# First raw-Bass version of a two-layer cross-attention and FFN block: hand-placed semaphores on five engines, split-fp16 scores, ternary-weight FFN, token-modulated FFN

A Trainium2 kernel in raw Bass, reviewed for correctness before it was run.

## The reference

~~~python
import numpy as np
import jax
import jax.numpy as jnp
def _softmax(x, axis=-1):
    return jax.nn.softmax(x, axis=axis)
def _gelu(x):
    return jax.nn.gelu(x, approximate=True)
def _silu(x):
    return jax.nn.silu(x)
def _sigmoid(x):
    return jax.nn.sigmoid(x)
def _layernorm(x, axis=-1, eps=1e-05):
    m = jnp.mean(x, axis=axis, keepdims=True)
    v = jnp.var(x, axis=axis, keepdims=True)
    return (x - m) / jnp.sqrt(v + eps)
def _scatter_add(tgt, idx, src, axis=0):
    return tgt.at[idx].add(src)
def _segment_sum(src, seg, n):
    return jax.ops.segment_sum(src, seg, n)
kernel_name = 'mk_xattn_ffn_d2_seqx_r8_e1b8ba'
def setup_inputs(seed: int=0):
    np.random.seed(seed)
    _w = jnp.asarray
    def _rec_inputs():
        import jax
        import jax.numpy as jnp
        _rk = jax.random.key(seed)
        x = 7.22e-05 + 1 * jax.random.normal(jax.random.fold_in(_rk, 1), (8, 128, 128), jnp.float32)
        _lenS = 128 - jax.random.randint(jax.random.fold_in(_rk, 7), (8,), 0, max(1, 128 // 4) + 1, jnp.int32)
        _lenS2 = 120 - jax.random.randint(jax.random.fold_in(_rk, 8), (8,), 0, max(1, 120 // 4) + 1, jnp.int32)
        _ctx_1024P = jax.random.normal(jax.random.fold_in(_rk, 11), (8, 16, 128), jnp.float32)
        _ctx_1024c = jax.random.dirichlet(jax.random.fold_in(_rk, 511), 0.3 * jnp.ones((16,), jnp.float32), (8, 120))
        _ctx_1024t = jnp.einsum('bsk,bkd->bsd', _ctx_1024c, _ctx_1024P)
        _ctx_1024t = _ctx_1024t * jax.lax.rsqrt(jnp.mean(jnp.square(_ctx_1024t)) + 1e-12) * 0.953939
        ctx_1024 = 4.13588e-05 + 0.999923 * (_ctx_1024t + 0.3 * jax.random.normal(jax.random.fold_in(_rk, 611), (8, 120, 128), jnp.float32))
        return (x, ctx_1024)
    x, ctx_1024 = _rec_inputs()
    def _L0_xattn_setup():
        import jax, jax.numpy as jnp
        import numpy as np
        EMBED_DIM = 128
        NUM_HEADS = 16
        HEAD_DIM = EMBED_DIM // NUM_HEADS
        B, L = (4, 256)
        NEG_INF = jnp.float32(-1e+30)
        def _split_heads(x):
            b, l, _ = x.shape
            return x.reshape(b, l, NUM_HEADS, HEAD_DIM).transpose(0, 2, 1, 3)
        key = jax.random.key(seed)
        ks = jax.random.split(key, 11)
        s = 1.0 / np.sqrt(EMBED_DIM)
        d = {'query': jax.random.normal(ks[0], (B, L, EMBED_DIM), jnp.float32), 'key': jax.random.normal(ks[1], (B, L, EMBED_DIM), jnp.float32), 'value': jax.random.normal(ks[2], (B, L, EMBED_DIM), jnp.float32), 'Wq': jax.random.uniform(ks[3], (EMBED_DIM, EMBED_DIM), jnp.float32, -s, s), 'bq': jax.random.uniform(ks[4], (EMBED_DIM,), jnp.float32, -s, s), 'Wk': jax.random.uniform(ks[5], (EMBED_DIM, EMBED_DIM), jnp.float32, -s, s), 'bk': jax.random.uniform(ks[6], (EMBED_DIM,), jnp.float32, -s, s), 'Wv': jax.random.uniform(ks[7], (EMBED_DIM, EMBED_DIM), jnp.float32, -s, s), 'bv': jax.random.uniform(ks[8], (EMBED_DIM,), jnp.float32, -s, s), 'Wo': jax.random.uniform(ks[9], (EMBED_DIM, EMBED_DIM), jnp.float32, -s, s), 'bo': jax.random.uniform(ks[10], (EMBED_DIM,), jnp.float32, -s, s)}
        return d
    _L0_xattn_all = _L0_xattn_setup()
    _L0_xattn_in = {k: v for k, v in _L0_xattn_all.items() if k in ('Wq', 'bq', 'Wk', 'bk', 'Wv', 'bv', 'Wo', 'bo')}
    del _L0_xattn_all
    def _L0_ffn_setup():
        import jax, jax.numpy as jnp
        import numpy as np
        HIDDEN = 128
        INNER = 512
        def _weight_quant(w):
            scale = 1.0 / jnp.clip(jnp.mean(jnp.abs(w)), 1e-05)
            wq = jnp.clip(jnp.round(w * scale), -1.0, 1.0) / scale
            return w + jax.lax.stop_gradient(wq - w)
        def _act_quant(x):
            scale = 127.0 / jnp.clip(jnp.max(jnp.abs(x), axis=-1, keepdims=True), 1e-05)
            xq = jnp.clip(jnp.round(x * scale), -128.0, 127.0) / scale
            return x + jax.lax.stop_gradient(xq - x)
        def _bitlinear(x, w):
            return jnp.einsum('bsi,oi->bso', _act_quant(x), _weight_quant(w))
        key = jax.random.key(seed)
        k0, k1, k2, k3 = jax.random.split(key, 4)
        x = jax.random.normal(k0, (4, 256, HIDDEN), dtype=jnp.float32)
        w_gate = jax.random.normal(k1, (INNER, HIDDEN), dtype=jnp.float32) / np.sqrt(HIDDEN)
        w_up = jax.random.normal(k2, (INNER, HIDDEN), dtype=jnp.float32) / np.sqrt(HIDDEN)
        w_down = jax.random.normal(k3, (HIDDEN, INNER), dtype=jnp.float32) / np.sqrt(INNER)
        return {'x': x, 'w_gate': w_gate, 'w_up': w_up, 'w_down': w_down}
    _L0_ffn_all = _L0_ffn_setup()
    _L0_ffn_in = {k: v for k, v in _L0_ffn_all.items() if k in ('w_gate', 'w_up', 'w_down')}
    del _L0_ffn_all
    def _L1_xattn_setup():
        import jax, jax.numpy as jnp
        import numpy as np
        HIDDEN = 128
        NUM_HEADS = 16
        HEAD_DIM = HIDDEN // NUM_HEADS
        SCALE = 1.0 / float(np.sqrt(HEAD_DIM))
        key = jax.random.key(seed)
        ks = jax.random.split(key, 10)
        B, SQ, SKV = (2, 256, 512)
        init = 0.02
        return {'query_states': jax.random.normal(ks[0], (B, SQ, HIDDEN), dtype=jnp.float32), 'key_value_states': jax.random.normal(ks[1], (B, SKV, HIDDEN), dtype=jnp.float32), 'Wq': jax.random.normal(ks[2], (HIDDEN, HIDDEN), dtype=jnp.float32) * init, 'bq': jnp.zeros((HIDDEN,), dtype=jnp.float32), 'Wk': jax.random.normal(ks[3], (HIDDEN, HIDDEN), dtype=jnp.float32) * init, 'bk': jnp.zeros((HIDDEN,), dtype=jnp.float32), 'Wv': jax.random.normal(ks[4], (HIDDEN, HIDDEN), dtype=jnp.float32) * init, 'bv': jnp.zeros((HIDDEN,), dtype=jnp.float32), 'Wo': jax.random.normal(ks[5], (HIDDEN, HIDDEN), dtype=jnp.float32) * init, 'bo': jnp.zeros((HIDDEN,), dtype=jnp.float32)}
    _L1_xattn_all = _L1_xattn_setup()
    _L1_xattn_in = {k: v for k, v in _L1_xattn_all.items() if k in ('Wq', 'bq', 'Wk', 'bk', 'Wv', 'bv', 'Wo', 'bo')}
    del _L1_xattn_all
    def _L1_ffn_setup():
        import jax, jax.numpy as jnp
        import numpy as np
        LORA_DIM = 16
        LORA_TOKEN_INDEX = 1
        B, S, D, H = (4, 256, 128, 512)
        key = jax.random.key(seed)
        ks = jax.random.split(key, 6)
        x = jax.random.normal(ks[0], (B, S, D), dtype=jnp.float32)
        W1 = jax.random.normal(ks[1], (H, D), dtype=jnp.float32) * 0.02
        b1 = jnp.zeros((H,), dtype=jnp.float32)
        W2 = jax.random.normal(ks[2], (D, H), dtype=jnp.float32) * 0.02
        b2 = jnp.zeros((D,), dtype=jnp.float32)
        scale = jnp.asarray(0.001, dtype=jnp.float32)
        return {'x': x, 'W1': W1, 'b1': b1, 'W2': W2, 'b2': b2, 'scale': scale}
    _L1_ffn_all = _L1_ffn_setup()
    _L1_ffn_in = {k: v for k, v in _L1_ffn_all.items() if k in ('W1', 'b1', 'W2', 'b2', 'scale')}
    del _L1_ffn_all
    return {'x': x, 'ctx_1024': ctx_1024, 'L0_xattn_Wq': _L0_xattn_in['Wq'], 'L0_xattn_bq': _L0_xattn_in['bq'], 'L0_xattn_Wk': _L0_xattn_in['Wk'], 'L0_xattn_bk': _L0_xattn_in['bk'], 'L0_xattn_Wv': _L0_xattn_in['Wv'], 'L0_xattn_bv': _L0_xattn_in['bv'], 'L0_xattn_Wo': _L0_xattn_in['Wo'], 'L0_xattn_bo': _L0_xattn_in['bo'], 'L0_ffn_w_gate': _L0_ffn_in['w_gate'], 'L0_ffn_w_up': _L0_ffn_in['w_up'], 'L0_ffn_w_down': _L0_ffn_in['w_down'], 'L1_xattn_Wq': _L1_xattn_in['Wq'], 'L1_xattn_bq': _L1_xattn_in['bq'], 'L1_xattn_Wk': _L1_xattn_in['Wk'], 'L1_xattn_bk': _L1_xattn_in['bk'], 'L1_xattn_Wv': _L1_xattn_in['Wv'], 'L1_xattn_bv': _L1_xattn_in['bv'], 'L1_xattn_Wo': _L1_xattn_in['Wo'], 'L1_xattn_bo': _L1_xattn_in['bo'], 'L1_ffn_W1': _L1_ffn_in['W1'], 'L1_ffn_b1': _L1_ffn_in['b1'], 'L1_ffn_W2': _L1_ffn_in['W2'], 'L1_ffn_b2': _L1_ffn_in['b2'], 'L1_ffn_scale': _L1_ffn_in['scale']}
def reference(x, ctx_1024, L0_xattn_Wq, L0_xattn_bq, L0_xattn_Wk, L0_xattn_bk, L0_xattn_Wv, L0_xattn_bv, L0_xattn_Wo, L0_xattn_bo, L0_ffn_w_gate, L0_ffn_w_up, L0_ffn_w_down, L1_xattn_Wq, L1_xattn_bq, L1_xattn_Wk, L1_xattn_bk, L1_xattn_Wv, L1_xattn_bv, L1_xattn_Wo, L1_xattn_bo, L1_ffn_W1, L1_ffn_b1, L1_ffn_W2, L1_ffn_b2, L1_ffn_scale):
    import jax
    import jax.numpy as jnp
    def _L0_xattn_ref(query, key, value, Wq, bq, Wk, bk, Wv, bv, Wo, bo):
        import jax, jax.numpy as jnp
        import numpy as np
        EMBED_DIM = 128
        NUM_HEADS = 16
        HEAD_DIM = EMBED_DIM // NUM_HEADS
        B, L = (4, 256)
        NEG_INF = jnp.float32(-1e+30)
        def _split_heads(x):
            b, l, _ = x.shape
            return x.reshape(b, l, NUM_HEADS, HEAD_DIM).transpose(0, 2, 1, 3)
        q = _split_heads(query @ Wq.T + bq)
        k = _split_heads(key @ Wk.T + bk)
        v = _split_heads(value @ Wv.T + bv)
        scores = jnp.einsum('bhqd,bhkd->bhqk', q, k) / np.sqrt(HEAD_DIM)
        q_len, k_len = (query.shape[1], key.shape[1])
        causal = jnp.triu(jnp.ones((q_len, k_len), jnp.bool_), k=1)
        scores = jnp.where(causal[None, None], NEG_INF, scores)
        attn = jax.nn.softmax(scores, axis=-1)
        out = jnp.einsum('bhqk,bhkd->bhqd', attn, v)
        out = out.transpose(0, 2, 1, 3).reshape(query.shape[0], q_len, EMBED_DIM)
        return out @ Wo.T + bo
    def _L0_ffn_ref(x, w_gate, w_up, w_down):
        import jax, jax.numpy as jnp
        import numpy as np
        HIDDEN = 128
        INNER = 512
        def _weight_quant(w):
            scale = 1.0 / jnp.clip(jnp.mean(jnp.abs(w)), 1e-05)
            wq = jnp.clip(jnp.round(w * scale), -1.0, 1.0) / scale
            return w + jax.lax.stop_gradient(wq - w)
        def _act_quant(x):
            scale = 127.0 / jnp.clip(jnp.max(jnp.abs(x), axis=-1, keepdims=True), 1e-05)
            xq = jnp.clip(jnp.round(x * scale), -128.0, 127.0) / scale
            return x + jax.lax.stop_gradient(xq - x)
        def _bitlinear(x, w):
            return jnp.einsum('bsi,oi->bso', _act_quant(x), _weight_quant(w))
        gate = jax.nn.silu(_bitlinear(x, w_gate))
        up = _bitlinear(x, w_up)
        return _bitlinear(gate * up, w_down)
    def _L1_xattn_ref(query_states, key_value_states, Wq, bq, Wk, bk, Wv, bv, Wo, bo):
        import jax, jax.numpy as jnp
        import numpy as np
        HIDDEN = 128
        NUM_HEADS = 16
        HEAD_DIM = HIDDEN // NUM_HEADS
        SCALE = 1.0 / float(np.sqrt(HEAD_DIM))
        B, SQ, _ = query_states.shape
        _, SKV, _ = key_value_states.shape
        q = query_states @ Wq.T + bq
        k = key_value_states @ Wk.T + bk
        v = key_value_states @ Wv.T + bv
        q = q.reshape(B, SQ, NUM_HEADS, HEAD_DIM).transpose(0, 2, 1, 3) * SCALE
        k = k.reshape(B, SKV, NUM_HEADS, HEAD_DIM).transpose(0, 2, 1, 3)
        v = v.reshape(B, SKV, NUM_HEADS, HEAD_DIM).transpose(0, 2, 1, 3)
        scores = jnp.einsum('bhqd,bhkd->bhqk', q, k)
        attn = jax.nn.softmax(scores, axis=-1)
        ctx = jnp.einsum('bhqk,bhkd->bhqd', attn, v)
        ctx = ctx.transpose(0, 2, 1, 3).reshape(B, SQ, HIDDEN)
        return ctx @ Wo.T + bo
    def _L1_ffn_ref(x, W1, b1, W2, b2, scale):
        import jax, jax.numpy as jnp
        import numpy as np
        LORA_DIM = 16
        LORA_TOKEN_INDEX = 1
        B, S, D, H = (4, 256, 128, 512)
        Bx, Sx, Dx = x.shape
        Hx = W1.shape[0]
        lt = jax.lax.dynamic_slice_in_dim(x, LORA_TOKEN_INDEX, LORA_DIM, axis=1)
        even = lt[:, ::2, :]
        odd = lt[:, 1::2, :]
        m1 = (even[:, :4, :, None] * odd[:, :4, None, :]).reshape(Bx, Hx, Dx)
        m2 = (even[:, 4:, :, None] * odd[:, 4:, None, :]).reshape(Bx, Dx, Hx)
        h = jnp.einsum('bsd,hd->bsh', x, W1) + scale * jnp.einsum('bsd,bhd->bsh', x, m1) + b1
        h = jax.nn.gelu(h, approximate=False)
        out = jnp.einsum('bsh,oh->bso', h, W2) + scale * jnp.einsum('bsh,boh->bso', h, m2) + b2
        return out
    x = x + _L0_xattn_ref(_layernorm(x, axis=-1), ctx_1024, ctx_1024, L0_xattn_Wq, L0_xattn_bq, L0_xattn_Wk, L0_xattn_bk, L0_xattn_Wv, L0_xattn_bv, L0_xattn_Wo, L0_xattn_bo)
    x = x + _L0_ffn_ref(_layernorm(x, axis=-1), L0_ffn_w_gate, L0_ffn_w_up, L0_ffn_w_down)
    x = x + _L1_xattn_ref(_layernorm(x, axis=-1), ctx_1024, L1_xattn_Wq, L1_xattn_bq, L1_xattn_Wk, L1_xattn_bk, L1_xattn_Wv, L1_xattn_bv, L1_xattn_Wo, L1_xattn_bo)
    x = x + _L1_ffn_ref(_layernorm(x, axis=-1), L1_ffn_W1, L1_ffn_b1, L1_ffn_W2, L1_ffn_b2, L1_ffn_scale)
    return x
_drawn_inputs = setup_inputs
def setup_inputs(seed=0):
    import zlib
    import numpy as np
    out = dict(_drawn_inputs(seed))
    spreads = {'L1_xattn_bq': (0.0, 2.0),
     'L1_xattn_bk': (0.0, 2.0),
     'L1_xattn_bv': (0.0, 0.373),
     'L1_xattn_bo': (0.0, 0.1),
     'L1_ffn_b1': (0.0, 0.348),
     'L1_ffn_b2': (0.0, 0.1)}
    factors = {'L0_xattn_bq': 24.888, 'L0_xattn_bk': 64.0, 'L1_xattn_Wq': 8.0, 'L1_xattn_Wk': 8.0}
    for name, (base, spread) in spreads.items():
        noise = np.random.default_rng([zlib.crc32(name.encode()), seed]).standard_normal(out[name].shape)
        drawn = base * np.exp(spread * noise) if base else spread * noise
        out[name] = jnp.asarray(drawn.astype(out[name].dtype))
    for name, factor in factors.items():
        out[name] = (out[name] * factor).astype(out[name].dtype)
    return out
~~~

## The kernel

A first version; none has passed the check yet.

The kernel keeps all eight batches in SBUF and software-pipelines both attention layers over the five engines, with hand-counted semaphores and all eight PSUM banks in use. Scores come from one fp16 contraction per head group. Each head has 32 rows holding q and k as high and low halves, plus two rows that carry the negated row maximum, so the second pass gives transposed, already shifted scores for the exponential. A block-diagonal copy of K, built by DMA, lets four heads share one 128-row contraction. FFN0 runs on exact bf16 integers after magic-number rounding. FFN1 folds the token outer products into per-batch weights.

~~~python
from contextlib import ExitStack
import numpy as np
import concourse.bass as bass
from concourse import mybir
ALU = mybir.AluOpType
ACT = mybir.ActivationFunctionType
AX = mybir.AxisListType
F32 = mybir.dt.float32
F16 = mybir.dt.float16
BF16 = mybir.dt.bfloat16
B, S, D = 8, 128, 128
KK = 120
H, HD = 16, 8
L = 2
R = 32
G = H * R // 128
PER = H // G
LG = L * G
VW = HD + 1
INNER = 512
NC = INNER // 128
SCALE = 1.0 / float(np.sqrt(HD))
EPS = 1e-5
ROUND = 1.5 * 2.0 ** 23
TINY = 1e-5
QMAX = 127.0
ODD, EVEN = 2, 1
NP = 8
PAIR_ROWS = 32
W_KV, W_Q, W_O = 0, 512, 768
BI_KV, BI_Q, BI_O, BI_2, BI_S = 0, 512, 768, 1024, 1152
BI_N = 1153
def build(nc, x_in, ctx_t, w_att, w_ffn0, w_ffn1, bias_row, b1_col, id32, id16, idbf, mask_a, mask_b, out):
    with ExitStack() as ctx:
        def sb(name, shape, dt=F32):
            return ctx.enter_context(nc.sbuf_tensor(name, shape, dt))
        def ps(name, shape, dt=F32):
            return ctx.enter_context(nc.psum_tensor(name, shape, dt))
        def sem(name):
            return ctx.enter_context(nc.semaphore(name))
        x = sb("x", [128, B, D])
        xb = sb("xb", [128, B, D])
        ctxt = sb("ctxt", [128, B * KK])
        watt = sb("watt", [128, 1024])
        wf0 = sb("wf0", [128, 3, INNER])
        wf1 = sb("wf1", [128, 2, INNER])
        bias = sb("bias", [128, BI_N])
        b1c = sb("b1c", [128, NC])
        i32 = sb("i32", [128, 128])
        i16 = sb("i16", [128, 128], F16)
        ibf = sb("ibf", [128, 128], BF16)
        maska = sb("maska", [128, KK], BF16)
        maskb = sb("maskb", [KK, 128], BF16)
        ones = sb("ones", [128, 128])
        mhalf = sb("mhalf", [128, 1])
        bqs = sb("bqs", [128, L * D])
        kvf = sb("kvf", [KK, 2, 512])
        kx = sb("kx", [KK, 2, L * H, R], F16)
        ks = sb("ks", [128, 2, LG * KK], F16)
        kbd = sb("kbd", [128, B, PER, LG * KK], F16)
        vx = sb("vx", [KK, B, L * H, VW])
        st = sb("st", [128, 2, 6])
        mv = sb("mv", [128, 2, 2])
        ve = sb("ve", [128, 2])
        rs = sb("rs", [128, 2])
        xn = sb("xn", [128, 2, D])
        xnt = sb("xnt", [128, 2, 128])
        qf = sb("qf", [128, 2, D])
        qx = sb("qx", [128, 2, H, R], F16)
        qsa = sb("qsa", [128, 2, G, 128], F16)
        qsb = sb("qsb", [128, 2, G, 128], F16)
        mx = sb("mx", [128, 2, H])
        pt = sb("pt", [KK, 4, 512])
        rec = sb("rec", [128, 2, H])
        on = sb("on", [128, 2, D])
        ot = sb("ot", [128, 2, 128])
        wsum = sb("wsum", [128, 3])
        wmc = sb("wmc", [128, 3])
        wrec = sb("wrec", [128, 3])
        wdq = sb("wdq", [128, 3])
        wtmp = sb("wtmp", [128, 2, INNER])
        wq = sb("wq", [128, 3, INNER], BF16)
        xa = sb("xa", [128, 2, 4])
        xsc = sb("xsc", [128, 2, 2])
        xr = sb("xr", [128, 2, D])
        xq = sb("xq", [128, 2, D], BF16)
        xqt = sb("xqt", [128, 2, 128], BF16)
        gate = sb("gate", [128, 2, INNER])
        hid = sb("hid", [128, 2, INNER])
        ha = sb("ha", [128, 2, 5])
        hr = sb("hr", [128, 2, INNER])
        hq = sb("hq", [128, 2, INNER], BF16)
        hqt = sb("hqt", [128, 2, NC, 128], BF16)
        xh = sb("xh", [PAIR_ROWS, 2, D], F16)
        xl = sb("xl", [PAIR_ROWS, 2, D], F16)
        osc = sb("osc", [128, 2, NP])
        w1e = sb("w1e", [128, 2, INNER])
        w2e = sb("w2e", [128, 2, NC, D])
        ht = sb("ht", [128, 2, NC, 128])
        psA = ps("psA", [128, 2, 512])
        psB = ps("psB", [128, 2, 512])
        psO = ps("psO", [128, 512])
        psT = ps("psT", [128, 2, 512], F16)
        psK = ps("psK", [128, 512])
        psX = ps("psX", [128, 4, 128])
        XNT, PQ, OT, PY = range(4)
        d_x0, d_x1, d_ctx, d_watt, d_bias, d_id, d_mask = (sem(n) for n in (
            "d_x0", "d_x1", "d_ctx", "d_watt", "d_bias", "d_id", "d_mask"))
        d_wf0, d_wf1, d_b1, d_out = sem("d_wf0"), sem("d_wf1"), sem("d_b1"), sem("d_out")
        d_kbd = [sem("d_kbd0"), sem("d_kbd1")]
        s_init = sem("s_init")
        s_kzero = sem("s_kzero")
        s_bqs = sem("s_bqs")
        s_kv, s_kvf, s_khi, s_kx, s_vx, s_kt, s_ks = (sem(n) for n in (
            "s_kv", "s_kvf", "s_khi", "s_kx", "s_vx", "s_kt", "s_ks"))
        s_st, s_mv, s_ve, s_rs, s_xn = (sem(n) for n in ("s_st", "s_mv", "s_ve", "s_rs", "s_xn"))
        s_tx, s_xnt, s_q, s_qf, s_qz, s_qx = (sem(n) for n in ("s_tx", "s_xnt", "s_q", "s_qf", "s_qz", "s_qx"))
        s_qta, s_qsa, s_a, s_max, s_mhi, s_shift = (sem(n) for n in (
            "s_qta", "s_qsa", "s_a", "s_max", "s_mhi", "s_shift"))
        s_qtb, s_qsb, s_b, s_exp, s_pv = (sem(n) for n in ("s_qtb", "s_qsb", "s_b", "s_exp", "s_pv"))
        s_rec, s_on, s_to, s_ot, s_y, s_x, s_xb = (sem(n) for n in (
            "s_rec", "s_on", "s_to", "s_ot", "s_y", "s_x", "s_xb"))
        s_ws, s_wt, s_wm, s_wr, s_wq = (sem(n) for n in ("s_ws", "s_wt", "s_wm", "s_wr", "s_wq"))
        s_fn, s_fx, s_xq, s_tq, s_xqt, s_g, s_u, s_gate, s_h = (sem(n) for n in (
            "s_fn", "s_fx", "s_xq", "s_tq", "s_xqt", "s_g", "s_u", "s_gate", "s_h"))
        s_ha, s_hr, s_hq, s_th, s_hqt = (sem(n) for n in ("s_ha", "s_hr", "s_hq", "s_th", "s_hqt"))
        s_xh, s_xl, s_eb, s_osc, s_w1e, s_w2e, s_hp, s_ht = (sem(n) for n in (
            "s_xh", "s_xl", "s_eb", "s_osc", "s_w1e", "s_w2e", "s_hp", "s_ht"))
        ATT0, FFN0, ATT1, FFN1 = range(4)
        TX = {ATT0: 0, ATT1: B, FFN1: 2 * B}
        YC = {ATT0: 0, FFN0: B, ATT1: 2 * B, FFN1: 3 * B}
        block = ctx.enter_context(nc.Block())
        @block.sync
        def _(sp):
            xv = x_in.rearrange("b s d -> s b d")
            sp.dma_start(x[:, 0:2, :], xv[:, 0:2, :]).then_inc(d_x0, 16)
            sp.dma_start(watt[:, :], w_att).then_inc(d_watt, 16)
            sp.dma_start(ctxt[:, :], ctx_t).then_inc(d_ctx, 16)
            sp.dma_start(x[:, 2:B, :], xv[:, 2:B, :]).then_inc(d_x1, 16)
            sp.dma_start(wf0[:, :, :], w_ffn0.rearrange("p (a n) -> p a n", a=3)).then_inc(d_wf0, 16)
            sp.dma_start(wf1[:, :, :], w_ffn1.rearrange("p (a n) -> p a n", a=2)).then_inc(d_wf1, 16)
            sp.dma_start(b1c[:, :], b1_col).then_inc(d_b1, 16)
            for b in range(B):
                sp.wait_ge(s_kzero, b + 1)
                sp.wait_ge(s_ks, b + 1)
                for i in range(PER):
                    sp.dma_start(kbd[R * i:R * i + R, b, i, :],
                                 ks[R * i:R * i + R, b % 2, :]).then_inc(d_kbd[b % 2], 16)
            for b in range(B):
                sp.wait_ge(s_x, FFN1 * B + b + 1)
                sp.dma_start(out[b, :, :], x[:, b, :]).then_inc(d_out, 16)
            sp.wait_ge(d_out, 16 * B)
        @block.gpsimd
        def _(pool):
            pool.memset(mhalf[:, :], -0.5).then_inc(s_init, 1)
            pool.memset(kx[:, :, :, :].rearrange("p a h r -> p (a h r)").bitcast(F32), 0.0).then_inc(s_init, 1)
            pool.memset(qx[:, :, :, :].rearrange("p a h r -> p (a h r)").bitcast(F32), 0.0).then_inc(s_init, 1)
            pool.wait_ge(s_init, 3)
            pool.memset(kx[:, :, :, 3 * HD:3 * HD + 2].rearrange("p a h r -> p (a h) r"), 1.0).then_inc(s_init, 1)
            pool.memset(vx[:, :, :, HD:VW].rearrange("p b h r -> p (b h) r"), 1.0).then_inc(s_init, 1)
            pool.memset(ones[:, :], 1.0).then_inc(s_init, 1)
            pool.wait_ge(s_init, 6)
            def zero_kbd(b):
                pool.memset(kbd[:, b, :, :].rearrange("p i n -> p (i n)").bitcast(F32), 0.0).then_inc(s_kzero, 1)
            def split_k(b):
                k = kvf[:, b % 2, 0:256].rearrange("p (h d) -> p h d", d=HD)
                pool.wait_ge(s_kvf, b + 1)
                if b >= 2:
                    pool.wait_ge(s_kt, b - 1)
                hi = kx[:, b % 2, :, 0:3 * HD].rearrange("p h (c d) -> p h c d", d=HD)
                pool.tensor_copy(hi[:, :, 0, :], k).then_inc(s_khi, 1)
                pool.tensor_copy(hi[:, :, 2, :], k).then_inc(s_khi, 1)
                pool.wait_ge(s_khi, 2 * b + 2)
                pool.tensor_tensor(hi[:, :, 1, :], k, hi[:, :, 0, :], ALU.subtract).then_inc(s_kx, 1)
                pool.tensor_copy(vx[:, b, :, 0:HD],
                                 kvf[:, b % 2, 256:512].rearrange("p (h d) -> p h d", d=HD)).then_inc(s_vx, 1)
            def rstd(n):
                pool.wait_ge(s_mv, n + 1)
                pool.tensor_scalar(ve[:, n % 2:n % 2 + 1], mv[:, n % 2, 1:2], EPS, None, ALU.add).then_inc(s_ve, 1)
                pool.wait_ge(s_ve, n + 1)
                pool.tensor_tensor(rs[:, n % 2:n % 2 + 1], ve[:, n % 2:n % 2 + 1], mhalf[:, :],
                                   ALU.pow).then_inc(s_rs, 1)
            def add_bias(ph, b, count, col):
                if ph == ATT0:
                    pool.wait_ge(d_x0 if b < 2 else d_x1, 16)
                    pool.wait_ge(d_bias, 16)
                else:
                    pool.wait_ge(s_x, B * (ph - 1) + b + 1)
                pool.tensor_tensor(xb[:, b, :], x[:, b, :], bias[:, col:col + D], ALU.add).then_inc(s_xb, 1)
            def split_q(j):
                q = qf[:, j % 2, :].rearrange("p (h d) -> p h d", d=HD)
                if j >= 2:
                    pool.wait_ge(s_qtb, j - 1)
                pool.memset(qx[:, j % 2, :, 3 * HD:3 * HD + 2], 0.0).then_inc(s_qz, 1)
                pool.wait_ge(s_qf, j + 1)
                hi = qx[:, j % 2, :, 0:3 * HD].rearrange("p h (c d) -> p h c d", d=HD)
                pool.tensor_copy(hi[:, :, 0, :], q).then_inc(s_qz, 1)
                pool.tensor_copy(hi[:, :, 1, :], q).then_inc(s_qz, 1)
                pool.wait_ge(s_qz, 3 * j + 3)
                pool.tensor_tensor(hi[:, :, 2, :], q, hi[:, :, 0, :], ALU.subtract).then_inc(s_qx, 1)
            def quantize_weight(w):
                pool.wait_ge(s_wr, 1)
                if w == 0:
                    pool.wait_ge(d_wf0, 16)
                pool.tensor_scalar(wtmp[:, 0, :], wf0[:, w, :], wrec[:, w:w + 1], ROUND,
                                   ALU.mult, ALU.add).then_inc(s_wt, 1)
                pool.wait_ge(s_wt, 2 * w + 1)
                pool.tensor_scalar(wtmp[:, 1, :], wtmp[:, 0, :], ROUND, 1.0,
                                   ALU.subtract, ALU.min).then_inc(s_wt, 1)
                pool.wait_ge(s_wt, 2 * w + 2)
                pool.tensor_scalar(wq[:, w, :], wtmp[:, 1, :], -1.0, None, ALU.max).then_inc(s_wq, 1)
            def attention(ly):
                ph = ATT1 if ly else ATT0
                j0, n0 = ly * B, ph * B
                if ly == 0:
                    rstd(n0)
                    zero_kbd(0)
                    split_k(0)
                    rstd(n0 + 1)
                    zero_kbd(1)
                    split_q(j0)
                    split_k(1)
                    zero_kbd(2)
                    rstd(n0 + 2)
                    split_k(2)
                    split_q(j0 + 1)
                else:
                    rstd(n0)
                    rstd(n0 + 1)
                    split_q(j0)
                    rstd(n0 + 2)
                    split_q(j0 + 1)
                for t in range(B):
                    if t + 3 < B:
                        rstd(n0 + t + 3)
                        if ly == 0:
                            zero_kbd(t + 3)
                            split_k(t + 3)
                    add_bias(ph, t, 0, BI_O + ly * D)
                    if t + 2 < B:
                        split_q(j0 + t + 2)
                    if ly == 0 and t >= 5:
                        quantize_weight(t - 5)
            attention(0)
            for b in range(B):
                rstd(FFN0 * B + b)
            attention(1)
            for b in range(B):
                n = FFN1 * B + b
                rstd(n)
                k = TX[FFN1] + b
                pool.wait_ge(s_xn, k + 1)
                if b >= 2:
                    pool.wait_ge(s_eb, b - 1)
                pool.tensor_copy(xh[:, b % 2, :], xn[0:PAIR_ROWS, k % 2, :]).then_inc(s_xh, 1)
                pool.wait_ge(s_xh, b + 1)
                pool.tensor_tensor(xl[:, b % 2, :], xn[0:PAIR_ROWS, k % 2, :], xh[:, b % 2, :],
                                   ALU.subtract).then_inc(s_xl, 1)
                add_bias(FFN1, b, 0, BI_2)
        @block.scalar
        def _(act):
            act.dma_start(bias[:, :], bias_row.to_broadcast([128, BI_N])).then_inc(d_bias, 16)
            act.dma_start(i32[:, :], id32).then_inc(d_id, 16)
            act.dma_start(i16[:, :], id16).then_inc(d_id, 16)
            act.dma_start(ibf[:, :], idbf).then_inc(d_id, 16)
            act.dma_start(maska[:, :], mask_a).then_inc(d_mask, 16)
            act.dma_start(maskb[:, :], mask_b).then_inc(d_mask, 16)
            def copy_xnt(k):
                act.wait_ge(s_tx, k + 1)
                act.copy(xnt[:, k % 2, :], psX[:, XNT, :]).then_inc(s_xnt, 1)
            def copy_ks(b):
                act.wait_ge(s_kt, b + 1)
                if b >= 2:
                    act.wait_ge(d_kbd[b % 2], 64 * (b // 2))
                act.copy(ks[:, b % 2, :], psK[:, :].bitcast(F16)[:, 0:LG * KK]).then_inc(s_ks, 1)
            def copy_qsa(j):
                act.wait_ge(s_qta, j + 1)
                act.copy(qsa[:, j % 2, :, :], psT[:, 0, :].rearrange("p (g s) -> p g s", g=G)).then_inc(s_qsa, 1)
            def exp(u):
                act.wait_ge(s_b, u + 1)
                if u >= 4:
                    act.wait_ge(s_pv, u - 3)
                act.activation(pt[:, u % 4, :], psB[0:KK, u % 2, :], ACT.Exp).then_inc(s_exp, 1)
            def copy_ot(j):
                act.wait_ge(s_to, j + 1)
                act.copy(ot[:, j % 2, :], psX[:, OT, :]).then_inc(s_ot, 1)
            def attention(ly):
                j0, k0 = ly * B, TX[ATT1 if ly else ATT0]
                copy_xnt(k0)
                if ly == 0:
                    copy_ks(0)
                copy_xnt(k0 + 1)
                if ly == 0:
                    copy_ks(1)
                copy_qsa(j0)
                if ly == 0:
                    copy_ks(2)
                for t in range(B):
                    j = j0 + t
                    exp(4 * j)
                    if t >= 1:
                        copy_ot(j - 1)
                    if t + 1 < B:
                        copy_qsa(j + 1)
                    exp(4 * j + 1)
                    exp(4 * j + 2)
                    if ly == 0 and t + 3 < B:
                        copy_ks(t + 3)
                    exp(4 * j + 3)
                    if t + 2 < B:
                        copy_xnt(k0 + t + 2)
                copy_ot(j0 + B - 1)
            attention(0)
            def copy_xqt(b):
                act.wait_ge(s_tq, b + 1)
                if b >= 2:
                    act.wait_ge(s_u, b - 1)
                act.copy(xqt[:, b % 2, :], psT[:, 0, 0:128].bitcast(BF16)).then_inc(s_xqt, 1)
            def silu(b):
                act.wait_ge(s_g, b + 1)
                act.wait_ge(s_fx, b + 1)
                if b >= 2:
                    act.wait_ge(s_h, b - 1)
                act.activation(gate[:, b % 2, :], psA[:, 0, :], ACT.Silu,
                               scale=xsc[:, b % 2, 0:1]).then_inc(s_gate, 1)
            def copy_hqt(b):
                act.wait_ge(s_th, b + 1)
                if b >= 2:
                    act.wait_ge(s_y, YC[FFN0] + b - 1)
                act.copy(hqt[:, b % 2, :, :],
                         psT[:, 1, :].bitcast(BF16).rearrange("p (c s) -> p c s", c=NC)).then_inc(s_hqt, 1)
            copy_xqt(0)
            silu(0)
            for b in range(B):
                if b + 1 < B:
                    copy_xqt(b + 1)
                    silu(b + 1)
                copy_hqt(b)
            attention(1)
            def gelu(b):
                act.wait_ge(s_hp, b + 1)
                if b == 0:
                    act.wait_ge(d_b1, 16)
                if b >= 2:
                    act.wait_ge(s_y, YC[FFN1] + b - 1)
                for c in range(NC):
                    act.activation(ht[:, b % 2, c, :], psB[:, b % 2, c * 128:(c + 1) * 128], ACT.Gelu,
                                   bias=b1c[:, c:c + 1]).then_inc(s_ht, 1)
            copy_xnt(TX[FFN1])
            for b in range(B):
                if b + 1 < B:
                    copy_xnt(TX[FFN1] + b + 1)
                gelu(b)
        @block.vector
        def _(dve):
            def stats(n):
                ph, b = n // B, n % B
                if ph == ATT0:
                    dve.wait_ge(d_x0 if b < 2 else d_x1, 16)
                else:
                    dve.wait_ge(s_x, B * (ph - 1) + b + 1)
                dve.bn_stats(st[:, n % 2, :], x[:, b, :]).then_inc(s_st, 1)
                dve.wait_ge(s_st, n + 1)
                dve.bn_aggr(mv[:, n % 2, :], st[:, n % 2, :]).then_inc(s_mv, 1)
            def norm(ph, b):
                n, k = ph * B + b, TX[ph] + b
                dve.wait_ge(s_rs, n + 1)
                if k >= 2:
                    dve.wait_ge(s_tx, k - 1)
                if ph == FFN1 and b >= 2:
                    dve.wait_ge(s_xl, b - 1)
                dve.tensor_scalar(xn[:, k % 2, :], x[:, b, :], mv[:, n % 2, 0:1], rs[:, n % 2:n % 2 + 1],
                                  ALU.subtract, ALU.mult).then_inc(s_xn, 1)
            def bias_kv(b):
                dve.wait_ge(s_kv, b + 1)
                if b == 0:
                    dve.wait_ge(d_bias, 16)
                if b >= 2:
                    dve.wait_ge(s_vx, b - 1)
                dve.tensor_tensor(kvf[:, b % 2, :], psK[0:KK, :], bias[0:KK, BI_KV:BI_KV + 512],
                                  ALU.add).then_inc(s_kvf, 1)
            def scale_q(j):
                ly = j // B
                dve.wait_ge(s_q, j + 1)
                if j == 0:
                    dve.wait_ge(s_bqs, 1)
                if j >= 2:
                    dve.wait_ge(s_qx, j - 1)
                dve.scalar_tensor_tensor(out=qf[:, j % 2, :], in0=psX[:, PQ, :], scalar=SCALE,
                                         in1=bqs[:, ly * D:(ly + 1) * D], op0=ALU.mult,
                                         op1=ALU.add).then_inc(s_qf, 1)
            def row_max(u):
                dve.wait_ge(s_a, u + 1)
                dve.tensor_reduce(mx[:, (u // G) % 2, PER * (u % G):PER * (u % G) + PER],
                                  psA[:, u % 2, 0:PER * KK].rearrange("p (i k) -> p i k", i=PER),
                                  AX.X, ALU.max).then_inc(s_max, 1)
            def shift(j):
                dve.wait_ge(s_max, G * (j + 1))
                dve.tensor_scalar(qx[:, j % 2, :, 3 * HD], mx[:, j % 2, :], -1.0, None, ALU.mult).then_inc(s_mhi, 1)
                dve.wait_ge(s_mhi, j + 1)
                dve.scalar_tensor_tensor(out=qx[:, j % 2, :, 3 * HD + 1], in0=mx[:, j % 2, :], scalar=-1.0,
                                         in1=qx[:, j % 2, :, 3 * HD], op0=ALU.mult,
                                         op1=ALU.subtract).then_inc(s_shift, 1)
            def copy_qsb(j):
                dve.wait_ge(s_qtb, j + 1)
                dve.tensor_copy(qsb[:, j % 2, :, :],
                                psT[:, 1, :].rearrange("p (g s) -> p g s", g=G)).then_inc(s_qsb, 1)
            def divide(j):
                o = psO[:, 0:H * VW].rearrange("p (h v) -> p h v", v=VW)
                dve.wait_ge(s_pv, G * (j + 1))
                dve.reciprocal(rec[:, j % 2, :], o[:, :, HD]).then_inc(s_rec, 1)
                dve.wait_ge(s_rec, j + 1)
                if j >= 2:
                    dve.wait_ge(s_to, j - 1)
                dve.tensor_tensor(on[:, j % 2, :].rearrange("p (h d) -> p h d", d=HD), o[:, :, 0:HD],
                                  rec[:, j % 2, :].unsqueeze(2).to_broadcast([128, H, HD]),
                                  ALU.mult).then_inc(s_on, 1)
            def residual(ph, b, xbc):
                dve.wait_ge(s_y, YC[ph] + b + 1)
                dve.wait_ge(s_xb, xbc)
                dve.tensor_tensor(x[:, b, :], psX[:, PY, :], xb[:, b, :], ALU.add).then_inc(s_x, 1)
            def weight_means():
                dve.wait_ge(d_wf0, 16)
                dve.tensor_reduce(wsum[:, :], wf0[:, :, :], AX.X, ALU.add,
                                  apply_absolute_value=True).then_inc(s_ws, 1)
            def weight_scales():
                dve.wait_ge(s_wm, 1)
                dve.tensor_scalar(wmc[:, :], psO[:, 480:483], 1.0 / (INNER * D), TINY,
                                  ALU.mult, ALU.max).then_inc(s_ws, 1)
                dve.wait_ge(s_ws, 2)
                dve.tensor_scalar(wdq[:, :], wmc[:, :], 1.0 / QMAX, None, ALU.mult).then_inc(s_ws, 1)
                dve.reciprocal(wrec[:, :], wmc[:, :]).then_inc(s_wr, 1)
            def attention(ly):
                ph = ATT1 if ly else ATT0
                j0, n0 = ly * B, ph * B
                stats(n0)
                if ly == 0:
                    bias_kv(0)
                norm(ph, 0)
                stats(n0 + 1)
                norm(ph, 1)
                if ly == 0:
                    dve.wait_ge(d_bias, 16)
                    dve.tensor_scalar(bqs[:, :], bias[:, BI_Q:BI_Q + L * D], SCALE, None, ALU.mult).then_inc(s_bqs, 1)
                scale_q(j0)
                if ly == 0:
                    bias_kv(1)
                stats(n0 + 2)
                scale_q(j0 + 1)
                if ly == 0:
                    bias_kv(2)
                norm(ph, 2)
                for g in range(G):
                    row_max(G * j0 + g)
                shift(j0)
                for t in range(B):
                    j = j0 + t
                    copy_qsb(j)
                    if ly == 0 and t + 3 < B:
                        bias_kv(t + 3)
                    if t + 1 < B:
                        row_max(G * (j + 1))
                        row_max(G * (j + 1) + 1)
                    if t >= 1:
                        residual(ph, t - 1, ly * B + t)
                    if ly == 0 and t == 4:
                        weight_scales()
                    if t + 3 < B:
                        stats(n0 + t + 3)
                    if t + 1 < B:
                        row_max(G * (j + 1) + 2)
                        row_max(G * (j + 1) + 3)
                        shift(j + 1)
                    if t + 3 < B:
                        norm(ph, t + 3)
                    divide(j)
                    if t + 2 < B:
                        scale_q(j + 2)
                    if ly == 0 and t == 3:
                        weight_means()
                residual(ph, B - 1, ly * B + B)
            attention(0)
            fx, fh = [0], [0]
            def chain(ins, s, c):
                c[0] += 1
                ins.then_inc(s, 1)
                dve.wait_ge(s, c[0])
            def quantize_x(b):
                n, r = FFN0 * B + b, b % 2
                dve.wait_ge(s_rs, n + 1)
                chain(dve.tensor_scalar(xr[:, r, :], x[:, b, :], mv[:, n % 2, 0:1], rs[:, n % 2:n % 2 + 1],
                                        ALU.subtract, ALU.mult), s_fn, fx)
                chain(dve.tensor_reduce(xa[:, r, 0:1], xr[:, r, :], AX.X, ALU.max, apply_absolute_value=True),
                      s_fn, fx)
                chain(dve.tensor_scalar(xa[:, r, 1:2], xa[:, r, 0:1], TINY, None, ALU.max), s_fn, fx)
                chain(dve.reciprocal(xa[:, r, 2:3], xa[:, r, 1:2]), s_fn, fx)
                dve.tensor_scalar(xsc[:, r, :], wdq[:, 0:2], xa[:, r, 1:2], None, ALU.mult).then_inc(s_fx, 1)
                chain(dve.tensor_scalar(xa[:, r, 3:4], xa[:, r, 2:3], QMAX, None, ALU.mult), s_fn, fx)
                chain(dve.tensor_scalar(xr[:, r, :], xr[:, r, :], xa[:, r, 3:4], ROUND, ALU.mult, ALU.add),
                      s_fn, fx)
                if b >= 2:
                    dve.wait_ge(s_tq, b - 1)
                dve.tensor_scalar(xq[:, r, :], xr[:, r, :], ROUND, QMAX, ALU.subtract, ALU.min).then_inc(s_xq, 1)
            def hidden(b):
                r = b % 2
                dve.wait_ge(s_u, b + 1)
                dve.wait_ge(s_gate, b + 1)
                dve.scalar_tensor_tensor(out=hid[:, r, :], in0=psA[:, 1, :], scalar=xsc[:, r, 1:2],
                                         in1=gate[:, r, :], op0=ALU.mult, op1=ALU.mult).then_inc(s_h, 1)
                dve.wait_ge(s_h, b + 1)
                chain(dve.tensor_reduce(ha[:, r, 0:1], hid[:, r, :], AX.X, ALU.max, apply_absolute_value=True),
                      s_ha, fh)
                chain(dve.tensor_scalar(ha[:, r, 1:2], ha[:, r, 0:1], TINY, None, ALU.max), s_ha, fh)
                chain(dve.reciprocal(ha[:, r, 2:3], ha[:, r, 1:2]), s_ha, fh)
                chain(dve.tensor_scalar(ha[:, r, 4:5], wdq[:, 2:3], ha[:, r, 1:2], None, ALU.mult), s_ha, fh)
                chain(dve.tensor_scalar(ha[:, r, 3:4], ha[:, r, 2:3], QMAX, None, ALU.mult), s_ha, fh)
                dve.tensor_scalar(hr[:, r, :], hid[:, r, :], ha[:, r, 3:4], ROUND, ALU.mult, ALU.add).then_inc(s_hr, 1)
                dve.wait_ge(s_hr, b + 1)
                if b >= 2:
                    dve.wait_ge(s_th, b - 1)
                dve.tensor_scalar(hq[:, r, :], hr[:, r, :], ROUND, QMAX, ALU.subtract, ALU.min).then_inc(s_hq, 1)
            def down_residual(b):
                dve.wait_ge(s_y, YC[FFN0] + b + 1)
                dve.scalar_tensor_tensor(out=x[:, b, :], in0=psX[:, PY, :], scalar=ha[:, b % 2, 4:5],
                                         in1=x[:, b, :], op0=ALU.mult, op1=ALU.add).then_inc(s_x, 1)
            stats(FFN0 * B)
            quantize_x(0)
            for b in range(B):
                if b + 1 < B:
                    stats(FFN0 * B + b + 1)
                    quantize_x(b + 1)
                hidden(b)
                if b >= 1:
                    down_residual(b - 1)
            down_residual(B - 1)
            attention(1)
            def odd_scales(b):
                k = TX[FFN1] + b
                dve.wait_ge(s_xnt, k + 1)
                dve.tensor_scalar(osc[:, b % 2, :], xnt[:, k % 2, ODD:ODD + 2 * NP:2], bias[:, BI_S:BI_S + 1],
                                  None, ALU.mult).then_inc(s_osc, 1)
            def weights(b):
                r = b % 2
                dve.wait_ge(s_osc, b + 1)
                dve.wait_ge(s_eb, b + 1)
                if b == 0:
                    dve.wait_ge(d_wf1, 16)
                if b >= 2:
                    dve.wait_ge(s_y, YC[FFN1] + b - 1)
                for i in range(NC):
                    c = slice(i * 128, (i + 1) * 128)
                    dve.scalar_tensor_tensor(out=w1e[:, r, c], in0=psA[:, 0, c], scalar=osc[:, r, i:i + 1],
                                             in1=wf1[:, 0, c], op0=ALU.mult, op1=ALU.add).then_inc(s_w1e, 1)
                for i in range(NC):
                    o = slice(i * 32, (i + 1) * 32)
                    dve.scalar_tensor_tensor(
                        out=w2e[:, r, :, o],
                        in0=psA[:, 1, i * 128:(i + 1) * 128].rearrange("p (q r) -> p r q", r=NC),
                        scalar=osc[:, r, NC + i:NC + i + 1],
                        in1=wf1[:, 1, :].rearrange("p (r o) -> p r o", r=NC)[:, :, o],
                        op0=ALU.mult, op1=ALU.add).then_inc(s_w2e, 1)
            stats(FFN1 * B)
            norm(FFN1, 0)
            stats(FFN1 * B + 1)
            for b in range(B):
                if b + 1 < B:
                    norm(FFN1, b + 1)
                odd_scales(b)
                weights(b)
                if b + 2 < B:
                    stats(FFN1 * B + b + 2)
                if b >= 1:
                    residual(FFN1, b - 1, 2 * B + b)
            residual(FFN1, B - 1, 3 * B)
        @block.tensor
        def _(pe):
            read = {"psX": None, "psT": None}
            def take(bank, reader, count):
                if read[bank]:
                    pe.wait_ge(*read[bank])
                read[bank] = (reader, count)
            def project_kv(b):
                if b == 0:
                    pe.wait_ge(d_ctx, 16)
                    pe.wait_ge(d_watt, 16)
                else:
                    pe.wait_ge(s_ks, b)
                pe.matmul(psK[0:KK, :], ctxt[:, b * KK:(b + 1) * KK], watt[:, W_KV:W_KV + 512],
                          start=True, stop=True).then_inc(s_kv, 1)
            def turn_k(b):
                pe.wait_ge(s_kx, b + 1)
                if b == 0:
                    pe.wait_ge(d_id, 48)
                for lg in range(LG):
                    mm = pe.transpose(psK[:, :].bitcast(F16)[:, lg * KK:(lg + 1) * KK],
                                      kx[:, b % 2, PER * lg:PER * (lg + 1), :].rearrange("p h r -> p (h r)"),
                                      i16[0:KK, 0:KK])
                mm.then_inc(s_kt, 1)
            def turn_xn(k):
                pe.wait_ge(s_xn, k + 1)
                if k == 0:
                    pe.wait_ge(d_id, 48)
                take("psX", s_xnt, k + 1)
                pe.transpose(psX[:, XNT, :], xn[:, k % 2, :], i32[:, :]).then_inc(s_tx, 1)
            def project_q(j, k):
                pe.wait_ge(s_xnt, k + 1)
                take("psX", s_qf, j + 1)
                c = W_Q + (j // B) * D
                pe.matmul(psX[:, PQ, :], xnt[:, k % 2, :], watt[:, c:c + D], start=True, stop=True).then_inc(s_q, 1)
            def turn_q(j, part, ready, reader, signal):
                pe.wait_ge(ready, j + 1)
                take("psT", reader, j + 1)
                for g in range(G):
                    mm = pe.transpose(psT[:, part, g * 128:(g + 1) * 128],
                                      qx[:, j % 2, PER * g:PER * (g + 1), :].rearrange("p h r -> p (h r)"),
                                      i16[:, :])
                mm.then_inc(signal, 1)
            def turn_qa(j):
                turn_q(j, 0, s_qx, s_qsa, s_qta)
            def turn_qb(j):
                turn_q(j, 1, s_shift, s_qsb, s_qtb)
            def pass_a(j, g):
                ly, b, u = j // B, j % B, G * j + g
                lg = ly * G + g
                if g == 0:
                    pe.wait_ge(s_qsa, j + 1)
                    pe.wait_ge(d_kbd[b % 2], 64 * (b // 2 + 1))
                    if j == 0:
                        pe.wait_ge(d_mask, 32)
                if u >= 2:
                    pe.wait_ge(s_max, u - 1)
                if ly == 0:
                    pe.matmul(psA[:, u % 2, 0:PER * KK], ibf[:, :],
                              maska[:, :].unsqueeze(1).to_broadcast([128, PER, KK]), start=True, stop=False)
                pe.matmul(psA[:, u % 2, 0:PER * KK], qsa[:, j % 2, g, :], kbd[:, b, :, lg * KK:(lg + 1) * KK],
                          start=ly == 1, stop=True).then_inc(s_a, 1)
            def pass_b(j, g):
                ly, b, u = j // B, j % B, G * j + g
                lg = ly * G + g
                if g == 0:
                    pe.wait_ge(s_qsb, j + 1)
                if u >= 2:
                    pe.wait_ge(s_exp, u - 1)
                if ly == 0:
                    pe.matmul(psB[0:KK, u % 2, :], ibf[0:KK, 0:KK],
                              maskb[:, :].unsqueeze(1).to_broadcast([KK, PER, 128]), start=True, stop=True,
                              skip_group_check=True)
                for i in range(PER):
                    mm = pe.matmul(psB[0:KK, u % 2, i * 128:(i + 1) * 128],
                                   kbd[:, b, i, lg * KK:(lg + 1) * KK], qsb[:, j % 2, g, :],
                                   start=ly == 1, stop=True, skip_group_check=ly == 0)
                mm.then_inc(s_b, 1)
            def values(j, g):
                ly, b, u = j // B, j % B, G * j + g
                pe.wait_ge(s_exp, u + 1)
                if g == 0:
                    if ly == 0:
                        pe.wait_ge(s_vx, b + 1)
                    if j >= 1:
                        pe.wait_ge(s_on, j)
                    if j == 4:
                        pe.wait_ge(s_ws, 2)
                for i in range(PER):
                    h = PER * g + i
                    mm = pe.matmul(psO[:, h * VW:(h + 1) * VW],
                                   pt[:, u % 4, i * 128:(i + 1) * 128], vx[:, b, ly * H + h, :],
                                   start=True, stop=True)
                mm.then_inc(s_pv, 1)
            def turn_o(j):
                pe.wait_ge(s_on, j + 1)
                take("psX", s_ot, j + 1)
                pe.transpose(psX[:, OT, :], on[:, j % 2, :], i32[:, :]).then_inc(s_to, 1)
            def project_o(j):
                ph = ATT1 if j >= B else ATT0
                pe.wait_ge(s_ot, j + 1)
                take("psX", s_x, ph * B + j % B + 1)
                c = W_O + (j // B) * D
                pe.matmul(psX[:, PY, :], ot[:, j % 2, :], watt[:, c:c + D], start=True, stop=True).then_inc(s_y, 1)
            def weight_sums():
                pe.wait_ge(s_ws, 1)
                pe.wait_ge(s_init, 6)
                pe.matmul(psO[:, 480:483], ones[:, :], wsum[:, :], start=True, stop=True).then_inc(s_wm, 1)
            def attention(ly):
                j0, k0 = ly * B, TX[ATT1 if ly else ATT0]
                if ly == 0:
                    project_kv(0)
                turn_xn(k0)
                project_q(j0, k0)
                if ly == 0:
                    turn_k(0)
                turn_xn(k0 + 1)
                if ly == 0:
                    project_kv(1)
                project_q(j0 + 1, k0 + 1)
                if ly == 0:
                    turn_k(1)
                turn_qa(j0)
                if ly == 0:
                    project_kv(2)
                for g in range(2):
                    pass_a(j0, g)
                if ly == 0:
                    turn_k(2)
                for g in range(2, G):
                    pass_a(j0, g)
                for t in range(B):
                    j = j0 + t
                    more = t + 1 < B
                    turn_qb(j)
                    pass_b(j, 0)
                    if t >= 1:
                        turn_o(j - 1)
                    if ly == 0 and t == 4:
                        weight_sums()
                    pass_b(j, 1)
                    if more:
                        turn_qa(j + 1)
                    if ly == 0 and t + 3 < B:
                        project_kv(t + 3)
                    if t >= 1:
                        project_o(j - 1)
                    if more:
                        pass_a(j + 1, 0)
                        pass_a(j + 1, 1)
                    values(j, 0)
                    pass_b(j, 2)
                    if more:
                        pass_a(j + 1, 2)
                    values(j, 1)
                    pass_b(j, 3)
                    if more:
                        pass_a(j + 1, 3)
                    if ly == 0 and t + 3 < B:
                        turn_k(t + 3)
                    if t + 2 < B:
                        turn_xn(k0 + t + 2)
                    values(j, 2)
                    values(j, 3)
                    if t + 2 < B:
                        project_q(j + 2, k0 + t + 2)
                turn_o(j0 + B - 1)
                project_o(j0 + B - 1)
            attention(0)
            def turn_xq(b):
                pe.wait_ge(s_xq, b + 1)
                take("psT", s_xqt, b + 1)
                pe.transpose(psT[:, 0, 0:128].bitcast(BF16), xq[:, b % 2, :], ibf[:, :]).then_inc(s_tq, 1)
            def gate_up(b):
                pe.wait_ge(s_xqt, b + 1)
                if b == 0:
                    pe.wait_ge(s_wq, 3)
                if b >= 1:
                    pe.wait_ge(s_gate, b)
                pe.matmul(psA[:, 0, :], xqt[:, b % 2, :], wq[:, 0, :], start=True, stop=True).then_inc(s_g, 1)
                if b >= 1:
                    pe.wait_ge(s_h, b)
                pe.matmul(psA[:, 1, :], xqt[:, b % 2, :], wq[:, 1, :], start=True, stop=True).then_inc(s_u, 1)
            def turn_hq(b):
                pe.wait_ge(s_hq, b + 1)
                take("psT", s_hqt, b + 1)
                for c in range(NC):
                    mm = pe.transpose(psT[:, 1, c * 128:(c + 1) * 128].bitcast(BF16),
                                      hq[:, b % 2, c * 128:(c + 1) * 128], ibf[:, :])
                mm.then_inc(s_th, 1)
            def down(b):
                pe.wait_ge(s_hqt, b + 1)
                take("psX", s_x, FFN0 * B + b + 1)
                for c in range(NC):
                    mm = pe.matmul(psX[:, PY, :], hqt[:, b % 2, c, :], wq[:, 2, c * 128:(c + 1) * 128],
                                   start=c == 0, stop=c == NC - 1)
                mm.then_inc(s_y, 1)
            turn_xq(0)
            gate_up(0)
            for b in range(B):
                if b + 1 < B:
                    turn_xq(b + 1)
                    gate_up(b + 1)
                turn_hq(b)
                down(b)
            attention(1)
            def spread_even(b):
                pe.wait_ge(s_xl, b + 1)
                if b >= 1:
                    pe.wait_ge(s_w2e, NC * b)
                for i in range(NP):
                    tok = EVEN + 2 * i
                    pick = i16[0:PAIR_ROWS, tok:tok + 1].to_broadcast([PAIR_ROWS, 128])
                    o = psA[:, i // NC, (i % NC) * 128:(i % NC + 1) * 128]
                    pe.matmul(o, pick, xh[:, b % 2, :], start=True, stop=False)
                    mm = pe.matmul(o, pick, xl[:, b % 2, :], start=False, stop=True)
                mm.then_inc(s_eb, 1)
            def inner(b):
                k = TX[FFN1] + b
                pe.wait_ge(s_xnt, k + 1)
                pe.wait_ge(s_w1e, NC * (b + 1))
                if b >= 2:
                    pe.wait_ge(s_ht, NC * (b - 1))
                for c in range(NC):
                    mm = pe.matmul(psB[:, b % 2, c * 128:(c + 1) * 128], w1e[:, b % 2, c * 128:(c + 1) * 128],
                                   xnt[:, k % 2, :], start=True, stop=True)
                mm.then_inc(s_hp, 1)
            def outer(b):
                pe.wait_ge(s_w2e, NC * (b + 1))
                take("psX", s_x, FFN1 * B + b + 1)
                for c in range(NC):
                    pe.wait_ge(s_ht, NC * b + c + 1)
                    mm = pe.matmul(psX[:, PY, :], ht[:, b % 2, c, :], w2e[:, b % 2, c, :],
                                   start=c == 0, stop=c == NC - 1)
                mm.then_inc(s_y, 1)
            turn_xn(TX[FFN1])
            spread_even(0)
            for b in range(B):
                inner(b)
                if b + 1 < B:
                    turn_xn(TX[FFN1] + b + 1)
                    spread_even(b + 1)
                outer(b)
def kernel(**inputs):
    import numpy as _np
    import ml_dtypes as _ml
    import concourse.bacc as _bacc
    from concourse import mybir as _mybir
    from concourse.bass_utils import run_bass_kernel_spmd as _run
    a = {k: _np.asarray(v) for k, v in inputs.items()}
    def chunks(w):
        return w.reshape(NC, 128, D).transpose(1, 0, 2).reshape(128, NC * D)
    rows = _np.arange(S)[:, None]
    keys = _np.arange(KK)[None, :]
    mask = _np.where(keys > rows, -1e30, 0.0).astype(_ml.bfloat16)
    eye = _np.eye(128, dtype=_np.float32)
    data = {
        "x_in": a["x"],
        "ctx_t": a["ctx_1024"].transpose(2, 0, 1).reshape(D, B * KK),
        "w_att": _np.concatenate([a[f"L{l}_xattn_{n}"].T for n, l in (
            ("Wk", 0), ("Wk", 1), ("Wv", 0), ("Wv", 1), ("Wq", 0), ("Wq", 1), ("Wo", 0), ("Wo", 1))], axis=1),
        "w_ffn0": _np.concatenate([a["L0_ffn_w_gate"].T, a["L0_ffn_w_up"].T, chunks(a["L0_ffn_w_down"].T)], axis=1),
        "w_ffn1": _np.concatenate([a["L1_ffn_W1"].T, chunks(a["L1_ffn_W2"].T)], axis=1),
        "bias_row": _np.concatenate([a[f"L{l}_xattn_{n}"] for n, l in (
            ("bk", 0), ("bk", 1), ("bv", 0), ("bv", 1), ("bq", 0), ("bq", 1), ("bo", 0), ("bo", 1))]
            + [a["L1_ffn_b2"], a["L1_ffn_scale"].reshape(1)])[None, :],
        "b1_col": a["L1_ffn_b1"].reshape(NC, 128).T,
        "id32": eye,
        "id16": eye.astype(_np.float16),
        "idbf": eye.astype(_ml.bfloat16),
        "mask_a": mask,
        "mask_b": mask.T,
    }
    nc = _bacc.Bacc("TRN2", target_bir_lowering=False, num_devices=1)
    arrays, args = {}, []
    for name, v in data.items():
        v = _np.ascontiguousarray(v)
        arrays[name] = v
        args.append(nc.dram_tensor(name, v.shape, _mybir.dt.from_np(v.dtype), kind="ExternalInput").ap())
    args.append(nc.dram_tensor("out", (B, S, D), _mybir.dt.float32, kind="ExternalOutput").ap())
    build(nc, *args)
    r = _run(nc, [arrays], core_ids=[0])
    return r.results[0]["out"]
~~~

## The check

The check is the build for the chip, then a run in the instruction-level simulator with its race detector on. The run must end, and the outputs must be finite and agree with the reference within bounds. The ways it can end:

A. it passes
B. a data race: two accesses to the same memory (SBUF, PSUM or DRAM) that nothing orders, a PSUM bank conflict among them
C. a semaphore race: a wait that different increments can meet, or an increment or clear that is not ordered with a wait and can change what the wait sees
D. deadlock or hang: instructions wait on each other for ever, whether the build finds the cycle, the simulator stops, or the run times out
E. NaN or inf turns up in an output or on the way
F. wrong values: finite, but they differ from the reference by more than the check allows
G. a read of memory that was never written or still holds another tile's data, or an access out of bounds
H. the build refuses the kernel: no space, an operand or instruction that the hardware rules do not allow, or a check of the builder such as low-precision accumulation
I. the chip stops the program with an error

## The review, before the run

**PSUM.** psA 2, psB 2, and psO, psT, psK, psX one each make exactly eight banks.
- psX and psT are shared by several producers. `take(bank, reader, count)` makes every PE write wait for the previous reader, so neither PE against a reader nor ACT against DVE can meet there. The chain holds across phases: `project_o(7)` leaves (s_x, 8), which `down(0)` waits for, and `down(7)` leaves (s_x, 16) for `turn_xn(8)`.
- psA and psB alternate on `u % 2`, guarded by `s_max` and `s_exp` at u-1.
- In psK, `turn_k(b)` needs s_kx, hence s_kvf, and `project_kv(b)` needs s_ks.
- In psO, `weight_sums` follows `turn_o(3)`, which waits s_on 4. `values(4,0)` waits s_ws 2, after the DVE read of columns 480:483.
- Mask accumulation: the mask matmul in `pass_b` starts all 512 columns, then four matmuls with start False add to them. In `values`, the repeated starts clear only bits in a bank where nothing accumulates. This agrees with the zero-region rule of the Trainium skill's PSUM page.

**Counts.**
- s_x and s_y each run 8 per phase, matching `YC` and `FFN1 * B + b + 1`. s_xb reaches 24, matching `ly*B+t`, `2*B+b` and `3*B`.
- s_qz is 3 per j and s_khi 2 per b. The `chain` counters hold only their own increments, and s_fx is separate.
- d_kbd gets 64 per batch. Batch b+2's DMAs cannot start until `copy_ks(b+2)` has seen the earlier 64, so no partial sum can satisfy a wait. d_id, d_mask and d_out are waited only at full totals.

**Deadlock.** The prologue, t=0, t=1, t=4, t=7 and the FFN loops were walked across engines.
- The tight ring at trip t is `copy_ks(t+3)` ← `turn_k` ← `split_k` ← `rstd(t+3)` ← `stats(t+3)` ← `residual(t-1)` ← `project_o(t-1)` ← `copy_ot`. ACT issues that copy earlier in the trip, so the ring is open.
- In FFN1, `turn_xn(18)` waits s_x 25 from `residual(0)`. That needs `outer(0)` and `gelu(0)`, both issued earlier.

**Buffer reuse.**
- xn: s_tx k-1, plus `s_xl` in FFN1. qx: `s_qtb`. qf: `s_qx`. pt: `s_pv` u-3. on: `s_to`. kvf: `s_vx`.
- ks: d_kbd. hqt, w1e, w2e, ht: s_y. xsc: `hidden(b-2)` has already waited s_gate.
- mv and rs: `norm` waits s_rs before the next `stats` on that slot.
- Same-engine reads after writes have waits, or later own-engine waits that cover them. Some same-engine write-after-read, such as wtmp, relies on in-order execution, through a wait on a later instruction's increment.

**Uninitialised data.** kx, qx and kbd are fully zeroed before partial writes. `s_kzero` precedes each block DMA. In attention, only rows 0:KK of pt and psB are read.

**Layout.**
- m1 is even[p, d_e]·odd[p, d_o] at h = p·128+d_e, as `w1e` builds it. m2 has o = 32p + d_e//4 and h = 128(d_e%4) + d_o, matching `"p (q r) -> p r q"` and the 32-wide output slices.
- Even tokens are 1..15 and odd tokens 2..16, all inside the 32 rows kept in `xh`.
- Both masks have the right orientation.

**Numerics.** Dropping q_lo·k_lo costs about 2^-22 relative. The maximum is carried as two fp16 terms, and every masked row keeps key 0. Quantised integers up to 127 are exact in bf16. A few rounding flips in `hq` are possible, each worth one small quantum.

**Space.** SBUF use is about 175 KB per partition, under the usable size. There are about 80 semaphores.

**Least trust.** The operand forms the builder must accept deserve the least trust. These are Pool `tensor_tensor(..., ALU.pow)` against `mhalf`, the zero-step stationary `pick` in `spread_even`, and fp16 or bf16 bitcasts of PSUM as transpose outputs. The notes rule out none of them. Next comes `Silu`/`Gelu` agreement in the simulator.

A 68%, B 6%, C 2%, D 3%, E 2%, F 6%, G 2%, H 10%, I 1%.

Forecast: A

## The result

The version passed the check.

## Why

No earlier try and no run with a part left out is shown. The pass shows that the whole holds; what carries it is read from the code. Every slip below is not run.

**One bank, several producers.** `psX` holds four regions in one bank and `psT` two, with readers on ACT and DVE.
- `take` makes each group of PE writes to these two banks, after the first, wait for the reader of the group before: `pe.wait_ge(*read[bank])`.
- For `psT`, `turn_qb(j)` waits for s_qsa j+1. `copy_qsb(j)` waits for `turn_qb(j)`. `turn_qa(j+1)` in turn waits for s_qsb j+1, and `copy_qsa(j+1)` for `turn_qa(j+1)`, so ACT and DVE never read the bank together.
- One entry per region instead of per bank would have let PE write `psX` beside a reader.

**Columns 480:483 of `psO`.** `turn_o(3)` stands before `weight_sums` on PE and waits for s_on 4, so `divide(3)` has finished with the bank. `pe.wait_ge(s_ws, 2)`, under `if j == 4:`, holds `values(4, 0)` until DVE has read the sums. `residual(3)` and the two `row_max` calls ahead of `weight_scales` need from PE only `project_o(3)` and `pass_a(5, 0..1)`, which PE issues before that wait. Without it, PE could write the bank while DVE reads it.

**DMA counts.** Each batch adds 4·16 = 64 to `d_kbd[b % 2]`. Batch b+2's copies follow `copy_ks(b+2)`, which waits for `64 * (b // 2)` in its own index, that is, for all of batch b. `pass_a` waits for `64 * (b // 2 + 1)`. One semaphore for both slots would have let batch b+1's partial counts meet batch b's wait.

**Accumulation.** In layer 0's `pass_b` the mask matmul starts all 512 columns of the bank, and the four head matmuls use `start=ly == 1`, which is False there. Had they started afresh, each would have overwritten the mask and the causal limit would be lost. In `spread_even` each start/stop pair ends before the next `start=True` in the bank. The Trainium skill's PSUM page says such a start clears status bits and not data.

**Slots.** `hidden(b)` rewrites `ha` slot b%2, and `down_residual(b-2)` ran one loop pass earlier. One pass later, it would scale by another batch's factor. In FFN1, `dve.wait_ge(s_xl, b - 1)` keeps `norm` off rows Pool still splits.

**Deadlock.** `turn_xn(18)` waits for s_x 25, from `residual(FFN1, 0)`. Ahead of that residual on DVE stand, in the same loop pass, `norm` for batch 2, `odd_scales(1)`, `weights(1)` and `stats` for batch 3. Among what these wait for are the results of `stats` from loop pass 0, of `turn_xn(17)` and of `spread_even(1)`; PE issues the last two before `outer(0)`.

**Numbers.** Scores sum hi·hi, hi·lo and lo·hi in fp32. The maximum travels as two fp16 terms: `3 * HD`, then the remainder in `3 * HD + 1`. Both are zeroed before pass A by `pool.memset(qx[:, j % 2, :, 3 * HD:3 * HD + 2], 0.0)`. Without that memset, from j = 2 on, slot j%2 would bring the shift of step j-2 into pass A. In exact arithmetic the shift cancels in the softmax, so the loss would be in range and precision.

**Not settled.** The margin to the bounds is not shown, nor how many roundings in `hq` or `xq` differ from the reference. Which same-engine waits the race detector needed is not shown either.

## On a chip

The Trainium skill's ScalarE page measures `exp` up to 165 ULP off, and such an error could move a rounding in FFN0. Whether Pool's `ALU.pow` and the zero-step stationary `pick` behave alike on silicon rests on nothing shown.

## The review in hindsight

The forecast was right. What decided it was treating shared banks as one resource, with `take` followed across phase ends, and counting the semaphores through all four phases.

The review put its least trust in operand forms: `ALU.pow` on Pool, the zero-step `pick`, and bitcast PSUM transposes. The build and the simulator accepted them. With no rule shown against them, 10% for H was a fair reserve.

Two remarks could be closer to the code. It says even and odd tokens are "all inside the 32 rows kept in `xh`". That is true of their positions, but only even tokens are taken from `xh`; the odd ones come from columns of `xnt` in `odd_scales`. It also gives `wtmp` as a case that "relies on in-order execution". For `wtmp[:, 0, :]` the code does more: `pool.wait_ge(s_wt, 2 * w + 2)` already proves its reader finished before the next weight overwrites it. Only `wtmp[:, 1, :]` leans on order, through a wait on a later instruction's increment. Neither point changes the result.

## What to carry to other kernels

When several engines use different regions of one PSUM bank, guard the bank and not the region, and follow the guard across phase boundaries. When several DMAs share a semaphore and a wait takes less than their full total, check that no later batch can start before the earlier batch's full count has been seen, since partial counts from two batches can add up to one wait. In a hand-ordered pipeline, for each wait find the instruction that meets it and list what stands ahead of that instruction on its own engine.
